# A change to a kernel

A Trainium2 kernel in raw Bass. Each change is traced through the code before it is run; then its result is given, and at the end why.

## The inputs

From the reference program:

~~~python
kernel_name = 'mk_seq_preln_d1_jaxref_r8_38cda3'
_drawn_inputs = setup_inputs
def setup_inputs(seed: int=0):
    np.random.seed(seed)
    _w = jnp.asarray
    def _L0_attn_setup():
        import jax, jax.numpy as jnp
        import numpy as np
        HEADS, D_MODEL, D_V = (16, 128, 64)
        D_K = D_MODEL // HEADS
        key = jax.random.key(seed)
        k1, k2, k3, k4, k5 = jax.random.split(key, 5)
        B, T = (2, 256)
        s = 1.0 / np.sqrt(D_MODEL)
        return {'x': jax.random.normal(k1, (B, T, D_MODEL), dtype=jnp.float32), 'Wq': jax.random.normal(k2, (D_MODEL, HEADS * D_K), dtype=jnp.float32) * s, 'Wk': jax.random.normal(k3, (D_MODEL, HEADS * D_K), dtype=jnp.float32) * s, 'Wv': jax.random.normal(k4, (D_MODEL, HEADS * D_V), dtype=jnp.float32) * s, 'Wo': jax.random.normal(k5, (HEADS * D_V, D_MODEL), dtype=jnp.float32) * (1.0 / np.sqrt(HEADS * D_V))}
    _L0_attn_in = _L0_attn_setup()
    def _L0_ffn_setup():
        import jax, jax.numpy as jnp
        import numpy as np
        NUM_EXPERTS = 8
        EXPERT_CAPACITY = 2.0
        key = jax.random.key(seed)
        k1, k2, k3, k4 = jax.random.split(key, 4)
        B, T, C, H, E = (4, 512, 128, 512, NUM_EXPERTS)
        x = jax.random.normal(k1, (B, T, C), jnp.float32)
        gate_w = jax.random.normal(k2, (C, E), jnp.float32) * 0.02
        w1 = jax.random.normal(k3, (E, C, H), jnp.float32) * 0.02
        w2 = jax.random.normal(k4, (E, H, C), jnp.float32) * 0.02
        return {'x': x, 'gate_w': gate_w, 'w1': w1, 'w2': w2}
    _L0_ffn_in = _L0_ffn_setup()
    _d = {'L0_attn_x': _L0_attn_in['x'], 'L0_attn_Wq': _L0_attn_in['Wq'], 'L0_attn_Wk': _L0_attn_in['Wk'], 'L0_attn_Wv': _L0_attn_in['Wv'], 'L0_attn_Wo': _L0_attn_in['Wo'], 'L0_ffn_gate_w': _L0_ffn_in['gate_w'], 'L0_ffn_w1': _L0_ffn_in['w1'], 'L0_ffn_w2': _L0_ffn_in['w2']}
    _x0 = _d['L0_attn_x']
    _d['L0_attn_x'] = jax.random.normal(jax.random.fold_in(jax.random.key(seed), 1), (16, 256, 128), dtype=_x0.dtype)
    del _x0
    return _d
def setup_inputs(seed=0):
    import zlib
    import numpy as np
    out = dict(_drawn_inputs(seed))
    spreads = {}
    factors = {'L0_ffn_gate_w': 5.358, 'L0_ffn_w1': 4.79, 'L0_ffn_w2': 4.711}
    for name, (base, spread) in spreads.items():
        noise = np.random.default_rng([zlib.crc32(name.encode()), seed]).standard_normal(out[name].shape)
        drawn = base * np.exp(spread * noise) if base else spread * noise
        out[name] = jnp.asarray(drawn.astype(out[name].dtype))
    for name, factor in factors.items():
        out[name] = (out[name] * factor).astype(out[name].dtype)
    return out
~~~

## The kernel

This version passes the check below. Parts that the changes do not touch are left out, as marked.

~~~python
import numpy as np
import concourse.bass as bass
from concourse import mybir
from contextlib import ExitStack
F32 = mybir.dt.float32
F32R = mybir.dt.float32r
BF16 = mybir.dt.bfloat16
U32 = mybir.dt.uint32
ALU = mybir.AluOpType
ACT = mybir.ActivationFunctionType
AX = mybir.AxisListType
P = 128
B, T, D = 16, 256, 128
TB = T // P
H, DK, DV = 16, 8, 64
HG = 4
G = H // HG
ROWS = P // HG
HALF = P // 2
UNITS = B * G
E, FF = 8, 512
CAP = 2 * T // E
# ... lines 23 to 25 left out
RING = 2
# ... lines 27 to 41 left out
def has(index, n):
    return not isinstance(index, int) or 0 <= index < n
def await_count(engine, sem, count):
    if not isinstance(count, int) or count > 0:
        engine.wait_ge(sem, count)
def bcast(ap, axis, n):
    ap = ap.unsqueeze(axis)
    shape = list(ap.shape)
    shape[axis] = n
    return ap.broadcast_to(shape)
def f32(ap):
    return ap.bitcast(F32)
def block_kernel(nc, x, w_q, w_k, w_v, w_o, gate_w, w1, w2, out):
    x_tiles = x.rearrange("b (t p) d -> p (b t) d", p=P)
    out_tiles = out.rearrange("b (t p) d -> p (b t) d", p=P)
    with ExitStack() as ctx:
# ... lines 58 to 61 left out
        def sem(name):
            return ctx.enter_context(nc.semaphore(name))
# ... lines 64 to 89 left out
        is_low = sb("is_low", [P, 2])
        hi_sign = sb("hi_sign", [P, 2])
# ... lines 92 to 105 left out
        with ExitStack() as early:
# ... lines 107 to 109 left out
            k_diag = [k_diag_even, sa("k_diag_odd", [P, G, HG, T], F32R)]
            qT = [sa(f"qT{r}", [P, G, T], F32R) for r in range(RING)]
# ... lines 112 to 114 left out
            v_odd = sa("v_odd", [P, TB, H * DV])
            v_sb = [sa("v_even", [P, TB, H * DV]), v_odd]
            wv_hi = sa("wv_hi", [P, H * DV], F32R)
            wv_lo = sa("wv_lo", [P, H * DV], F32R)
            qk_hi = sa("qk_hi", [P, 2, T], F32R)
            qk_lo = sa("qk_lo", [P, 2, T], F32R)
# ... lines 121 to 129 left out
            wo_sb = sa("wo_sb", [P, H * DV // P, D])
            wv_raw = sa("wv_raw", [P, H * DV])
            xT_hi = [sa(f"xT_hi{r}", [P, T], F32R) for r in range(RING)]
            xT_lo = [sa(f"xT_lo{r}", [P, T], F32R) for r in range(RING)]
            wqk_raw = sa("wqk_raw", [P, 2, H * DK])
            wqk_hi = sa("wqk_hi", [P, 2, H * DK], F32R)
            wqk_lo = sa("wqk_lo", [P, 2, H * DK], F32R)
# ... lines 137 to 149 left out
        q_rows = [nc.dram_tensor(f"q_rows{r}", [H, DK, 4, T], F32).ap() for r in range(RING)]
        k_rows = [nc.dram_tensor(f"k_rows{r}", [H, DK, 4, T], F32).ap() for r in range(RING)]
        tok_rows = nc.dram_tensor("tok_rows", [P, CAP], BF16).ap()
        s0_ps = ps("s0_ps", [P, HG, P])
        s1_ps = ps("s1_ps", [P, HG, T])
        t_ps = [ps(f"t_ps{r}", [P, 512]) for r in range(RING)]
        ctx_ps = ps("ctx_ps", [P, 2, T])
        misc_ps = [ps(f"misc_ps{r}", [P, 512]) for r in range(RING)]
        pick_ps = [misc_ps[0][:, :].rearrange("p (e s) -> p e s", e=E),
                   s0_ps[:, :, :].rearrange("p i (a s) -> p (i a) s", a=2)]
        h_ps = [s1_ps[:, 2 * r:2 * r + 2, :] for r in range(RING)]
        y_ps = t_ps[1][:, :].rearrange("p (q d) -> p q d", q=QB)
        side_ps = t_ps[0]
        out_ps = ctx_ps[:, :, :].rearrange("p t (a d) -> p t a d", a=2)
        last_halves = [to[:, 0:T].rearrange("p (a d) -> p a d", a=2) for to in (misc_ps[1], s1_ps[:, 0, :])]
        last_out_ps = [to.rearrange("p (t a d) -> p t a d", t=TB, a=2)
                       for to in (misc_ps[0][:, :], s0_ps[:, :, :].rearrange("p i q -> p (i q)"),
                                  t_ps[0][:, :], misc_ps[1][:, :])]
        last_place = [half for part in (xin_hi[0], xin_lo[0]) for half in
                      (part[:, 0:EP, :, :].rearrange("p e q s -> p e (q s)"),
# ... lines 170 to 176 stand in the diff
            return out_ps if b < LAST else last_out_ps[b - LAST]
        def place_of(b):
            return place[b % RING][:, :, :] if b < LAST else last_place[b - LAST]
        XPARTS = (0, 1, 4, 8, 12, 16)
        x_loaded = [sem(f"x_loaded{i}") for i in range(len(XPARTS) - 1)]
        wqk_loaded = sem("wqk_loaded")
        wv_loaded = sem("wv_loaded")
        wo_loaded = sem("wo_loaded")
        consts = sem("consts")
        consts2 = sem("consts2")
        zeroed = [sem(f"zeroed{r}") for r in range(RING)]
        halves = sem("halves")
# ... lines 189 to 192 left out
        stats1 = sem("stats1")
        var1_done = sem("var1_done")
        rstd1_done = sem("rstd1_done")
        xn1_ready = sem("xn1_ready")
        xT_done = sem("xT_done")
        xT_hi_done = sem("xT_hi_done")
        xT_ready = sem("xT_ready")
        qk_done = sem("qk_done")
        qk_hi_done = sem("qk_hi_done")
        qk_lo_done = sem("qk_lo_done")
        qk_stored = sem("qk_stored")
        zeroed_own = sem("zeroed_own")
# ... lines 205 to 211 stand in the diff
        v_done = sem("v_done")
        v_ready = sem("v_ready")
        s0_done = sem("s0_done")
        s1_done = sem("s1_done")
        max0 = sem("max0")
        max1 = sem("max1")
        exp0 = sem("exp0")
        exp1 = sem("exp1")
        filled0 = sem("filled0")
        inv0 = sem("inv0")
        inv1 = sem("inv1")
        normed = sem("normed")
# ... lines 224 to 268 left out
        y_lo_ready = sem("y_lo_ready")
        last_y_hi = sem("last_y_hi")
        last_y_ready = sem("last_y_ready")
        last_half_done = sem("last_half_done")
        last_half_added = sem("last_half_added")
        last_half_ready = sem("last_half_ready")
        place_ready = sem("place_ready")
        out_done = sem("out_done")
        out_hi_added = sem("out_hi_added")
        out_ready = sem("out_ready")
        stored = sem("stored")
        QK_STORES = 16 * 4
# ... lines 281 to 290 stand in the diff
            with engine.Fori(2, STATIC // 2) as pair:
                for k in range(2):
                    batch(pair * 2 + k, k)
            for b in range(STATIC, B):
                batch(b, b % 2)
        def at(u, units):
            return isinstance(u, int) and u in units
        block = ctx.enter_context(nc.Block())
        @block.sync
        def _(sp):
            def load_x(i):
                part = slice(XPARTS[i] * TB, XPARTS[i + 1] * TB)
                sp.dma_start(x_all[:, part, :], x_tiles[:, part, :]).then_inc(x_loaded[i], 16)
            def load_rows(b, groups, loaded, heads=range(HG)):
                sp.dma_start(f32(qT[b % RING][:, groups, :]),
                             q_rows[b % RING].rearrange("(j i) d r t -> (i d r) j t", j=G)[:, groups, :]).then_inc(loaded, 16)
                for i in heads:
                    sp.dma_start(f32(k_diag[b % RING][i * ROWS:(i + 1) * ROWS, groups, i, :]),
                                 k_rows[b % RING].rearrange("(j i) d r t -> i (d r) j t", j=G)[i][:, groups, :]).then_inc(loaded, 16)
            w2_parts = w2.rearrange("e (k p) c -> p e k c", p=P)
            load_x(0)
            sp.dma_start(wv_raw[:, :], w_v).then_inc(wv_loaded, 16)
            load_x(1)
            sp.dma_start(wo_sb[:, :, :], w_o.rearrange("(c p) n -> p c n", p=P)).then_inc(wo_loaded, 16)
            sp.dma_start(gate_sb[:, :], gate_w).then_inc(wo_loaded, 16)
            for b in range(B):
                sp.wait_ge(qk_hi_done, b + 1)
# ... lines 318 to 336 stand in the diff
                    load_rows(b, slice(1, G), qk_loaded)
                else:
                    load_rows(b, slice(0, G), qk_loaded)
                if b == 1:
                    for i in range(2, len(XPARTS) - 1):
                        load_x(i)
                if b == 4:
                    sp.dma_start(w1_raw[:, :, :], w1.rearrange("e c h -> c e h")).then_inc(w1_loaded, 16)
                if b == 6:
                    sp.dma_start(w2_first[:, :, :, :], w2_parts[:, 0:EP, :, :]).then_inc(w2_loaded, 16)
            rows = tok_rows.rearrange("(b e) s -> b (e s)", e=E)
            def store_toks(p):
                part = slice(p * HALF, (p + 1) * HALF)
                sp.wait_ge(row_ready[p], 1)
                sp.dma_start(tok_rows[part, :], tok_row[:, :]).then_inc(row_stored, 16)
                sp.wait_ge(row_stored, 16 * (p + 1))
            def load_toks(i):
                await_count(sp, pick_ready, (i - 1) * LB)
                if i < RING:
                    sp.wait_ge(qk_done, B)
                    sp.wait_ge(xT_done, B)
                    sp.wait_ge(wv_lo_done, 1)
                sp.dma_start(toks[i % RING][:, :, :],
                             bcast(rows[i * LB:(i + 1) * LB, :], 0, P)).then_inc(toks_loaded[i], 16)
# ... lines 361 to 363 left out
            sp.wait_ge(ctx_done, UNITS - G)
            sp.dma_start(w2_rest[:, :, :, :], w2_parts[:, EP:E, :, :]).then_inc(w2_loaded, 16)
# ... lines 366 to 370 left out
            with sp.Fori(0, LAST) as b:
                sp.wait_ge(out_ready, b + 1)
                sp.dma_start(out_tiles[:, bass.ds(b * TB, TB), :], x_all[:, bass.ds(b * TB, TB), :]).then_inc(stored, 16)
            for b in range(LAST, B - 1, 2):
                sp.wait_ge(out_ready, b + 1)
                sp.dma_start(out_tiles[:, b * TB:(b + 1) * TB, :], x_all[:, b * TB:(b + 1) * TB, :]).then_inc(stored, 16)
            sp.wait_ge(last_half_ready, 2)
            sp.dma_start(out_tiles[:, B * TB - 1:, :], x_all[:, B * TB - 1:, :]).then_inc(stored, 16)
            sp.wait_ge(stored, 16 * (B + 1))
        @block.gpsimd
        def _(pool):
# ... lines 382 to 404 left out
            def half_products():
                lower, upper = slice(0, HALF), slice(HALF, P)
                for rows, a in ((lower, 0), (upper, 1)):
                    nc.gpsimd.tensor_copy(half_masks[rows, 0, :], causal_halves[rows, a, :])
                    nc.gpsimd.tensor_copy(half_masks[rows, 1, :], causal_halves[rows, a, :])
# ... lines 410 to 422 left out
            def norm1_scale(b):
                pool.wait_ge(stats1, b + 1)
                nc.gpsimd.tensor_tensor(var1[:, :], mv1[:, :, 1], eps_sb[:, :], ALU.add).then_inc(var1_done, 1)
                pool.wait_ge(var1_done, b + 1)
                nc.gpsimd.tensor_tensor(rstd1[:, :], var1[:, :], neg_half[:, :], ALU.pow).then_inc(rstd1_done, 1)
            def norm_scale(b):
                pool.wait_ge(stats2, b + 1)
                nc.gpsimd.tensor_tensor(var2[:, :], mv2[:, :, 1], eps_sb[:, :], ALU.add).then_inc(var2_done, 1)
# ... lines 431 to 436 left out
            def batch(b, par):
                for j in range(G):
# ... lines 439 to 443 left out
                    if has(u, UNITS):
                        pool.wait_ge(inv0, u + 1)
                        await_count(pool, t_done, (u - 1) * 3)
                        nc.gpsimd.tensor_tensor(
                            probn[r][:, 0:HG * P].rearrange("p (i k) -> p i k", i=HG),
                            prob[r][:, 0:HG * P].rearrange("p (i k) -> p i k", i=HG),
                            bcast(inv[:, r, 0, :], 2, P), ALU.mult).then_inc(normed, 1)
                    if has(u, UNITS):
                        pool.wait_ge(inv1, u + 1)
                        nc.gpsimd.tensor_tensor(
                            probn[r][:, HG * P:].rearrange("p (i k) -> p i k", i=HG),
                            prob[r][:, HG * P:].rearrange("p (i k) -> p i k", i=HG),
                            bcast(inv[:, r, 1, :], 2, T), ALU.mult).then_inc(normed, 1)
            mask_shapes()
            norm1_scale(0)
            pool.wait_ge(rstd1_done, 1)
# ... lines 460 to 465 stand in the diff
                                        eps_sb[:, 0:1].broadcast_to([P, HG * T]), 0.0, None, ALU.mult).then_inc(zeroed[1], 1)
            nc.gpsimd.iota(tok_no[:, :], pattern=[[P, TB]], base=0, channel_multiplier=1,
                           allow_small_or_imprecise_dtypes=True).then_inc(numbered, 1)
            nc.gpsimd.iota(col_no[:, :], pattern=[[1, T]], base=0, channel_multiplier=0,
                           allow_small_or_imprecise_dtypes=True).then_inc(numbered, 1)
            batches(pool, batch)
            norm_scale(B - 2)
            for e in range(4):
                split_w1(e)
            norm_scale(B - 1)
            for e in range(4, E):
                split_w1(e)
# ... lines 478 to 483 left out
        def _(act):
            act.dma_start(wqk_raw[:, 0, :], w_q).then_inc(wqk_loaded, 16)
            act.dma_start(wqk_raw[:, 1, :], w_k).then_inc(wqk_loaded, 16)
            act.wait_ge(wqk_loaded, 32)
            for w in range(2):
                nc.scalar.activation(wqk_hi[:, w, :], wqk_raw[:, w, :], ACT.Copy,
                                     scale=(DK ** -0.5 if w == 0 else 1.0)).then_inc(w_hi, 1)
            def zero_keys(r, j, done):
                act.wait_ge(consts, 4)
                nc.scalar.activation(k_diag[r][:, j, :, :].rearrange("p i t -> p (i t)"),
                                     eps_sb[:, 0:1].broadcast_to([P, HG * T]), ACT.Copy, scale=0.0).then_inc(done, 1)
            def repeat_weights():
                act.wait_ge(w_hi, 2)
                for w in range(2):
# ... lines 498 to 503 stand in the diff
            def split_qk(b):
                act.wait_ge(qk_done, b + 1)
                await_count(act, qk_stored, QK_STORES * b)
                nc.scalar.activation(qk_hi[:, :, :], misc_ps[0][:, :].rearrange("p (a t) -> p a t", a=2),
                                     ACT.Copy).then_inc(qk_hi_done, 1)
            def copy_values(w, q, vb, source=misc_ps[0]):
                act.wait_ge(v_done, w + 1)
                await_count(act, ctx_done, w - q - G)
                nc.scalar.activation(v_sb[vb][:, q % 2, (q // 2) * 512:(q // 2 + 1) * 512],
                                     source[:, :], ACT.Copy).then_inc(v_ready, 1)
            def exps(r, block_, scores, keys, first, done):
# ... lines 515 to 518 left out
                last.then_inc(done, 1)
            def copy_turned(w, rm):
                act.wait_ge(t_done, w * 3 + 1)
                await_count(act, ctx_done, w - 1)
                nc.scalar.activation(probT[rm][:, 0:512], t_ps[rm][:, :], ACT.Copy).then_inc(t_act, 1)
            def copy_turned_late(w, rm):
                act.wait_ge(t_done, w * 3 + 2)
                nc.scalar.activation(probT[rm][:, 512:1024], t_ps[1 - rm][:, :], ACT.Copy).then_inc(t_act, 1)
            def copy_xg(b):
                act.wait_ge(xn2_ready, b + 1)
                nc.scalar.activation(xg_hi[:, bass.ds(b * TB, TB), :], xn2[:, :, :], ACT.Copy).then_inc(xg_hi_done, 1)
            def copy_sums(b):
# ... lines 531 to 533 left out
                nc.scalar.activation(xn2[:, :, :].rearrange("p t d -> p (t d)"), misc_ps[1][:, 0:T],
                                     ACT.Copy).then_inc(sums_copied, 1)
            def split_w1(ep):
                pair = slice(2 * ep, 2 * ep + 2)
# ... lines 538 to 541 left out
                nc.scalar.activation(w1_hi[:, pair, :], w1_raw[:, pair, :], ACT.Copy).then_inc(w1_hi_done, 1)
# ... lines 543 to 545 left out
            def copy_xin(b):
# ... lines 547 to 551 left out
                nc.scalar.activation(xin_hi[b // QB % RING][:, :, b % QB, :], pick_ps[b % RING],
                                     ACT.Copy).then_inc(xin_hi_ready, 1)
# ... lines 554 to 557 left out
            def split_y(m):
# ... lines 559 to 563 left out
                nc.scalar.activation(y_parts[m // QB % RING][:, :, m % EP, 0, :], y_sb[m % RING][:, :, :],
                                     ACT.Copy).then_inc(y_hi_ready, 1)
            def batch(b, par):
                for j in range(G):
# ... lines 568 to 573 left out
                    if at(u, (1,)):
                        copy_values(1, 1, 0, misc_ps[1])
# ... lines 576 to 594 left out
                    if j == 2 and has(b - 1, B):
                        copy_sums(b - 1)
                    if j == 1 and has(b - 2, B):
                        copy_xg(b - 2)
                    if at(u, (41,)):
                        weights(0)
                    if at(u, (W1_UNIT,)):
                        split_w1(0)
            repeat_weights()
            split_norms(0, 0)
            zero_keys(0, 0, zeroed_own)
            act.wait_ge(wv_loaded, 16)
# ... lines 607 to 616 stand in the diff
            act.wait_ge(max0, 1)
            exps(0, 0, s0_ps, P, 0, exp0)
            act.wait_ge(max1, 1)
            exps(0, 1, s1_ps, T, HG * P, exp1)
            split_qk(1)
            copy_values(0, 0, 0, misc_ps[1])
            batches(act, batch)
            copy_turned(63, 1)
            copy_xin(2)
            copy_turned_late(63, 1)
            split_w1(1)
            copy_xin(3)
            nc.scalar.activation(holds_gelu[:, :], eps_sb[:, 0:1], ACT.Gelu)
            copy_xg(B - 2)
            for n in range(B + 2):
                for b in GATHERED_AT.get(n, ()):
                    copy_xin(b)
                m = n - 2
                if n < B:
                    if n == 0:
                        act.wait_ge(v_done, UNITS)
                    if n == 1:
                        act.wait_ge(wo_done, UNITS)
                        act.wait_ge(qk_stored, QK_STORES * B)
# ... lines 641 to 669 left out
        def _(dve):
# ... lines 671 to 680 left out
            def norm(dst, src, mv, rstd, done):
                for tb in range(TB):
                    last = nc.vector.tensor_scalar(dst[:, tb, :], src(tb), mv[:, tb, 0:1], rstd[:, tb:tb + 1],
                                                   ALU.subtract, ALU.mult)
                last.then_inc(done, 1)
            def split_qk_weights():
                dve.wait_ge(w_hi, 2)
                nc.vector.scalar_tensor_tensor(out=wqk_lo[:, 0, :], in0=wqk_raw[:, 0, :], scalar=DK ** -0.5,
                                               in1=f32(wqk_hi[:, 0, :]), op0=ALU.mult, op1=ALU.subtract).then_inc(w_lo, 1)
                nc.vector.tensor_tensor(wqk_lo[:, 1, :], wqk_raw[:, 1, :], f32(wqk_hi[:, 1, :]),
                                        ALU.subtract).then_inc(w_lo, 1)
            def sign_copies():
                dve.wait_ge(consts2, 1)
                for w, low in enumerate((ident[:, :].rearrange("p (a l c) -> p a l c", a=HG, l=2)[:, :, 1, :],
                                         ident[:, :].rearrange("p (a l c) -> p a l c", a=2 * HG, l=2)[:, :, 1, :])):
                    nc.vector.tensor_reduce(out=is_low[:, w:w + 1], in_=low, axis=AX.XY, op=ALU.add).then_inc(signs, 1)
                dve.wait_ge(signs, 2)
                nc.vector.tensor_scalar(hi_sign[:, :], is_low[:, :], -2.0, 1.0, ALU.mult, ALU.add).then_inc(signs, 1)
            def repeat_weights():
                dve.wait_ge(w_lo, 2)
                for w in range(2):
                    nc.vector.tensor_copy(own_w_lo[:, w, :].rearrange("p (i r d) -> p i r d", i=HG, r=4),
# ... lines 703 to 722 stand in the diff
                nc.vector.tensor_scalar(k_diag[r][:, j, :, :].rearrange("p i t -> p (i t)"),
                                        eps_sb[:, 0:1].broadcast_to([P, HG * T]), 0.0, None, ALU.mult).then_inc(zeroed[r], 1)
            def norm1(b):
                dve.wait_ge(rstd1_done, b + 1)
                await_count(dve, xT_done, b)
                norm(xn1, lambda tb: x_all[:, b * TB + tb, :], mv1, rstd1, xn1_ready)
            def split_norms(b, par, source=misc_ps[0]):
                dve.wait_ge(xT_hi_done, b + 1)
                nc.vector.tensor_tensor(xT_lo[par][:, :], source[:, 0:T], f32(xT_hi[par][:, :]),
                                        ALU.subtract).then_inc(xT_ready, 1)
            def split_qk(b):
                dve.wait_ge(qk_hi_done, b + 1)
                nc.vector.tensor_tensor(qk_lo[:, :, :], misc_ps[0][:, :].rearrange("p (a t) -> p a t", a=2),
                                        f32(qk_hi[:, :, :]), ALU.subtract).then_inc(qk_lo_done, 1)
            def add_x(b):
                tiles = bass.ds(b * TB, TB)
                if isinstance(b, int) and b == B - 1:
                    dve.wait_ge(wo_done, B * G)
                    source = misc_ps[1][:, 0:T]
                else:
                    dve.wait_ge(sums_turned, b + 1)
                    source = misc_ps[1][:, T:2 * T]
                nc.vector.tensor_tensor(x_all[:, tiles, :], source.rearrange("p (t d) -> p t d", t=TB),
                                        x_all[:, tiles, :], ALU.add).then_inc(x1_ready, 1)
# ... lines 747 to 755 left out
            def copy_gate(b, source):
                dve.wait_ge(gate_done, b + 1)
                nc.vector.tensor_copy(gate_logit[:, bass.ds(b * TB, TB), :],
                                      source[:, 0:TB * E].rearrange("p (t e) -> p t e", t=TB)).then_inc(gate_ready, 1)
            def copy_x2T(b, source):
                dve.wait_ge(x2T_done, b + 1)
                await_count(dve, gate_done, b)
                nc.vector.tensor_copy(xn2T[:, :], source[:, 0:T]).then_inc(x2T_ready, 1)
# ... lines 764 to 772 left out
            def copy_turned(w, rm):
                dve.wait_ge(t_done, w * 3 + 3)
                await_count(dve, ctx_done, w - 1)
                nc.vector.tensor_copy(probT[rm][:, 1024:1536], t_ps[rm][:, :]).then_inc(t_dve, 1)
            def shift_logits(p):
# ... lines 778 to 782 left out
                nc.vector.tensor_tensor(shifted[:, :, :], logits, bcast(neg_top[:, :], 2, E),
                                        ALU.add).then_inc(route[p], 1)
            def softmax(p):
                dve.wait_ge(weight_done[p], 1)
                nc.vector.tensor_reduce(out=total[:, :], in_=shifted[:, :, :], axis=AX.X, op=ALU.add).then_inc(route[p], 1)
# ... lines 788 to 792 left out
                for tb in range(TB):
                    last = nc.vector.tensor_tensor(
                        probs[:, tb, :, :], shifted[:, :, :].rearrange("p (b t) e -> p t b e", t=TB)[:, tb, :, :],
                        bcast(inv_total[:, :].rearrange("p (b t) -> p t b", t=TB)[:, tb, :], 2, E), ALU.mult)
                last.then_inc(route[p], 1)
            def copy_probs(p, source):
                dve.wait_ge(probsT_done[p], 1)
                nc.vector.tensor_copy(left[:, :], source).then_inc(rounds[p], 1)
            def top_round(p, s):
                k, part = s // 3, s % 3
                if part == 0:
                    dve.wait_ge(rounds[p], 2 * k + 1)
                    nc.vector.max(out=top8[:, k, :], in_=left[:, :]).then_inc(rounds[p], 1)
                if part == 1:
                    dve.wait_ge(rounds[p], 2 * k + 2)
                    nc.vector.max_index(top_at[:, k, :], top8[:, k, :], left[:, :]).then_inc(found[p], 1)
                if part == 2:
# ... lines 810 to 812 left out
            def tops(p):
# ... lines 814 to 819 left out
                nc.vector.tensor_copy(tok_twice[:, :, :], bcast(at_, 1, 2)).then_inc(twice_ready[p], 1)
                nc.vector.tensor_copy(prob_twice[:, :, :],
                                      bcast(top8[:, :, :].rearrange("p k s -> p (k s)"), 1, 2)).then_inc(twice_ready[p], 1)
            def slots(p):
                dve.wait_ge(twiceT_done[p], 1)
                for to, at_ in ((slot_tok, T), (slot_prob, T + HALF)):
                    by_pair = side_ps[:, at_:at_ + HALF].rearrange("p (b ep h) -> p h ep b", b=PASS, h=2)
                    for half in range(2):
                        rows = slice(half * CAP, (half + 1) * CAP)
                        nc.vector.tensor_copy(to[rows, :, p * PASS:(p + 1) * PASS],
                                              by_pair[rows, half, :, :]).then_inc(slots_ready[p], 1)
# ... lines 831 to 864 left out
            def add_out(b):
                tiles = slice(b * TB, (b + 1) * TB)
                dve.wait_ge(out_done, b + 1)
                nc.vector.tensor_tensor(x_all[:, tiles, :], out_ps_of(b)[:, :, 0, :], x_all[:, tiles, :],
                                        ALU.add).then_inc(out_hi_added, 1)
                dve.wait_ge(out_hi_added, b + 1)
                nc.vector.tensor_tensor(x_all[:, tiles, :], out_ps_of(b)[:, :, 1, :], x_all[:, tiles, :],
                                        ALU.add).then_inc(out_ready, 1)
            def scale_y(m):
# ... lines 874 to 879 left out
                nc.vector.tensor_tensor(y_sb[m % RING][:, :, :], y_ps, bcast(chances, 2, D), ALU.mult).then_inc(y_ready, 1)
            def last_y():
# ... lines 882 to 884 left out
                nc.vector.tensor_tensor(parts[:, :, EP - 1, 0, :], y_ps, bcast(chances, 2, D), ALU.mult).then_inc(last_y_hi, 1)
                dve.wait_ge(last_y_hi, 1)
                for q in range(QB):
                    nc.vector.scalar_tensor_tensor(out=parts[:, q, EP - 1, 1, :], in0=y_ps[:, q, :], scalar=chances[:, q:q + 1],
                                                   in1=f32(parts[:, q, EP - 1, 0, :]), op0=ALU.mult,
                                                   op1=ALU.subtract).then_inc(last_y_ready, 1)
            def add_last_half(tb):
                tile = x_all[:, (B - 1) * TB + tb, :]
                dve.wait_ge(last_half_done, tb + 1)
                nc.vector.tensor_tensor(tile, last_halves[tb][:, 0, :], tile, ALU.add).then_inc(last_half_added, 1)
                dve.wait_ge(last_half_added, tb + 1)
                nc.vector.tensor_tensor(tile, last_halves[tb][:, 1, :], tile, ALU.add).then_inc(last_half_ready, 1)
            def batch(b, par):
                for j in range(G):
# ... lines 899 to 909 left out
                    if has(u + 2, UNITS) and has(u + 1, UNITS):
                        nc.vector.tensor_copy(s0_ps[:, :, :], bcast(causal[:, :], 1, HG)).then_inc(filled0, 1)
                    if j == 0 and has(b - 3, B):
                        if at(u, (44,)):
                            dve.wait_ge(probsT_done[0], 1)
                        copy_gate(b - 3, misc_ps[0])
                        if at(u, (44,)):
                            copy_probs(0, misc_ps[0][0:HALF, T:2 * T])
# ... lines 918 to 928 left out
                    if j == 1 and has(b - 2, B):
                        copy_x2T(b - 2, misc_ps[0])
# ... lines 931 to 982 left out
            split_norms(1, 1, misc_ps[1])
# ... lines 984 to 987 left out
            nc.vector.tensor_copy(s0_ps[:, :, :], bcast(causal[:, :], 1, HG)).then_inc(filled0, 1)
# ... lines 989 to 1059 left out
                    await_count(dve, out_done, b - 1)
                    placing(b)
            for b in range(LAST, B - 1):
                add_out(b)
            for tb in range(TB):
                add_last_half(tb)
        @block.tensor
        def _(pe):
            pe.wait_ge(consts2, 3)
            def split_product(out_, w_h, w_l, x_h, x_l):
                nc.tensor.matmul(out_, w_h, x_h, start=True, stop=False)
                nc.tensor.matmul(out_, w_h, x_l, start=False, stop=False)
# ... lines 1072 to 1081 stand in the diff
                    last = nc.tensor.transpose(to[:, tb * P:(tb + 1) * P], xn1[:, tb, :], ident[:, :])
                last.then_inc(xT_done, 1)
            def queries_keys(xb):
                for w in range(2):
                    last = split_product(misc_ps[0][:, w * T:(w + 1) * T], wqk_hi[:, w, :], wqk_lo[:, w, :],
                                         xT_hi[xb][:, :], xT_lo[xb][:, :])
                last.then_inc(qk_done, 1)
            def values(q, xb, to=misc_ps[0]):
                toks = slice((q % 2) * P, (q % 2 + 1) * P)
                cols = slice((q // 2) * 512, (q // 2 + 1) * 512)
                split_product(to[:, :], xT_hi[xb][:, toks], xT_lo[xb][:, toks],
                              wv_hi[:, cols], wv_lo[:, cols]).then_inc(v_done, 1)
            def first_scores(q, kb):
                nc.tensor.matmul(s0_ps[:, :, :], qT[kb][:, q, 0:P], k_diag[kb][:, q, :, 0:P], start=False, stop=True,
                                 skip_group_check=True).then_inc(s0_done, 1)
            def second_scores(q, kb):
                tiles = ((slice(0, HALF), 0), (slice(HALF, P), 2))
                for half in range(2):
                    cols = slice(P + half * HALF, P + (half + 1) * HALF)
                    for rows, i in tiles:
                        nc.tensor.matmul(s1_ps[:, i:i + 2, cols], half_rows[rows, half, :],
                                         bcast(half_masks[rows, half, :], 1, 2),
                                         start=(half == 0), stop=False, skip_group_check=True)
                for rows, i in tiles:
                    last = nc.tensor.matmul(s1_ps[:, i:i + 2, :], qT[kb][rows, q, P:T], k_diag[kb][rows, q, i:i + 2, :],
                                            start=False, stop=True, skip_group_check=True)
                last.then_inc(s1_done, 1)
            def turn(w, rm):
# ... lines 1110 to 1112 left out
                for f in range(2):
                    await_count(pe, *((t_act, w * 2) if f == 0 else (t_dve, w)))
                    t = t_ps[rm if f == 0 else 1 - rm][:, :].rearrange("p (i q) -> p i q", i=2)
# ... lines 1116 to 1119 left out
            def turn_last(w, rm):
                pe.wait_ge(t_act, w * 2 + 1)
                q1 = probn[rm][:, HG * P:].rearrange("p (i k) -> p i k", i=HG)
                t = t_ps[rm][:, :].rearrange("p (i q) -> p i q", i=HG)
# ... lines 1124 to 1143 left out
            def project(w, g, r):
                if not (isinstance(w, int) and w >= UNITS - G):
                    for c in range(2):
                        last = nc.tensor.matmul(misc_ps[1][:, 0:T], wo_sb[:, 2 * g + c, :], ctxT[r][:, c, :],
# ... lines 1148 to 1151 left out
                for tb in range(TB):
                    for c in range(2):
                        last = nc.tensor.matmul(misc_ps[1][:, tb * D:(tb + 1) * D], ctxT[r][:, c, tb * P:(tb + 1) * P],
# ... lines 1155 to 1157 left out
            def gate(b, to):
                for tb in range(TB):
                    last = nc.tensor.matmul(to[:, tb * E:(tb + 1) * E], xn2T[:, tb * P:(tb + 1) * P],
                                            gate_sb[:, :], start=True, stop=True)
                last.then_inc(gate_done, 1)
            def turn_norms(b, to):
                for tb in range(TB):
                    last = nc.tensor.transpose(to[:, tb * P:(tb + 1) * P], xn2[:, tb, :], ident[:, :])
                last.then_inc(x2T_done, 1)
            def turn_sums(b):
                pe.wait_ge(sums_copied, b + 1)
                for tb in range(TB):
                    last = nc.tensor.transpose(misc_ps[1][:, T + tb * P:T + (tb + 1) * P], xn2[:, tb, :], ident[:, :])
                last.then_inc(sums_turned, 1)
            def turn_probs(p, to):
                pe.wait_ge(route[p], 5)
                for tb in range(TB):
                    last = nc.tensor.transpose(to[:, tb * P:(tb + 1) * P], probs[:, tb, :, :].rearrange("p b e -> p (b e)"),
# ... lines 1176 to 1182 left out
            def gather(b):
# ... lines 1184 to 1187 left out
                for tb in range(TB):
                    for part in (xg_hi, xg_lo):
                        last = nc.tensor.matmul(pick_ps[b % RING], part[:, b * TB + tb, :], pick[b % RING][:, tb, :],
                                                start=(tb == 0 and part is xg_hi), stop=(tb == TB - 1 and part is xg_lo))
                last.then_inc(pick_done, 1)
            def hidden(n, k):
# ... lines 1194 to 1203 left out
                for c in range(2):
                    at_ = slice((2 * (k % 2) + c) * P, (2 * (k % 2) + c + 1) * P)
                    xh = xin_hi[quarter % RING][:, e, :, :].rearrange("p b s -> p (b s)")
                    xl = xin_lo[quarter % RING][:, e, :, :].rearrange("p b s -> p (b s)")
                    to = h_ps[k % 2][:, c, :]
                    nc.tensor.matmul(to, w1_hi[:, e, at_], xh, start=True, stop=False)
                    nc.tensor.matmul(to, w1_hi[:, e, at_], xl, start=False, stop=False)
                    last = nc.tensor.matmul(to, w1_lo[:, e, at_], xh, start=False, stop=True)
# ... lines 1212 to 1230 left out
                        last = nc.tensor.matmul(out_ps_of(b)[:, tb, :, :], place_of(b)[:, ep, tb * P:(tb + 1) * P],
                                                y_parts[b // QB % RING][:, b % QB, ep, :, :],
                                                start=(ep == 0 and (b < LAST or tb == 0)), stop=(ep == EP - 1),
                                                skip_group_check=b >= LAST)
                return last
            def batch(b, par):
                for j in range(G):
                    u = b * G + j
                    r1, r2, rm = (j + 1) % RING, j % RING, (j + 1) % RING
                    if has(u + 1, UNITS):
                        await_count(pe, exp1, u + 1)
                        second_scores((j + 1) % G, par if j < 3 else 1 - par)
# ... lines 1243 to 1254 stand in the diff
                    if j == 3 and has(b + 2, B):
                        pe.wait_ge(xT_ready, b + 3)
                        await_count(pe, v_ready, u + 2)
                        queries_keys(par)
                    if j == 0 and has(b - 3, B):
                        pe.wait_ge(x2T_ready, b - 2)
                        pe.wait_ge(v_ready, u + 2 if has(u + 1, UNITS) else UNITS)
                        gate(b - 3, misc_ps[0])
                        if at(u, (44,)):
                            turn_probs(0, misc_ps[0][0:HALF, T:2 * T])
                    if has(u - 1, UNITS):
                        turn(u - 1, rm)
                    if j == 1 and has(b - 2, B):
# ... lines 1268 to 1270 left out
                        turn_norms(b - 2, misc_ps[0])
# ... lines 1272 to 1285 left out
                    if has(u + 2, UNITS):
                        if at(u, (2,)):
                            pe.wait_ge(group_loaded, 2 * QK_LOADS)
# ... lines 1289 to 1294 left out
                    if has(u + 2, UNITS):
                        w, q = u + 2, (j + 2) % G
                        xb = par if j < 2 else 1 - par
                        if at(u, (0,)):
                            pe.wait_ge(qk_lo_done, 2)
# ... lines 1300 to 1305 left out
                        if j == 1:
                            await_count(pe, x2T_ready, b - 1 if has(b - 2, B) else 0)
                        if j == 2 and has(b + 2, B):
                            pe.wait_ge(xT_ready, b + 3)
                        if j == 3 and has(b + 2, B):
                            pe.wait_ge(qk_lo_done, b + 3)
                        values(q, xb)
            turn_first_norms(0)
            pe.wait_ge(w_hi, 2)
            pe.wait_ge(w_lo, 2)
            pe.wait_ge(xT_ready, 1)
            queries_keys(0)
# ... lines 1318 to 1323 stand in the diff
            second_scores(0, 0)
            pe.wait_ge(xT_ready, 2)
            pe.wait_ge(qk_lo_done, 1)
            queries_keys(1)
            pe.wait_ge(w_hi, 3)
            pe.wait_ge(wv_lo_done, 1)
            values(0, 0, misc_ps[1])
            pe.wait_ge(group_loaded, QK_LOADS)
            pe.wait_ge(filled0, 1)
            first_scores(1, 0)
            batches(pe, batch)
            turn(63, 1)
# ... lines 1336 to 1429 left out
~~~

## The check

Each version is built for the chip and then run in the instruction-level simulator with its race detector on. The run must end, and the outputs must be finite and agree with the reference within bounds. A version can fail by a data race, a semaphore race, a deadlock, NaN or inf, wrong values, a read of memory that it has not written, or a refusal by the build. The simulator fills memory that was never written with NaN and refuses most reads of bytes that still belong to an earlier tile.

## Change 1, to the kernel above

~~~diff
--- before.py
+++ after.py
@@ -170,7 +170,7 @@
                        part[:, EP:E, :, :].rearrange("p e q s -> p e (q s)"))]
         own_w_hi, own_w_lo = [k_diag[1][:, 0, k, :].rearrange("p (w c) -> p w c", w=2) for k in range(2)]
         own_hi = k_diag[1][:, 0, 2:4, :]
-        own_ps = misc_ps[1][:, :].rearrange("p (w t) -> p w t", w=2)
+        own_ps = [misc_ps[1][:, 0:T], t_ps[0][:, 0:T]]
         def w2_of(e):
             return w2_first[:, e, :, :] if e < EP else w2_rest[:, e - EP, :, :]
         def out_ps_of(b):
@@ -205,7 +205,11 @@
         signs = sem("signs")
         own_w = sem("own_w")
         own_done = sem("own_done")
-        own_hi_done = sem("own_hi_done")
+        own_q_hi_done = sem("own_q_hi_done")
+        own_k_hi_done = sem("own_k_hi_done")
+        own_k_done = sem("own_k_done")
+        own_keys_ready = sem("own_keys_ready")
+        group_stored = sem("group_stored")
         own_ready = sem("own_ready")
         qk_loaded = sem("qk_loaded")
         group_loaded = sem("group_loaded")
@@ -281,10 +285,11 @@
         QK_LOADS = 16 * (1 + HG)
         Q_HI, Q_LO = (0, q_rows, slice(0, 2)), (0, q_rows, slice(2, 4))
         K_HI, K_LO = (1, k_rows, slice(0, 4, 2)), (1, k_rows, slice(1, 4, 2))
-        def store_rows(engine, b, source, rows):
+        def store_rows(engine, b, source, rows, heads=slice(0, H), done=qk_stored):
             w, to, copies = rows
-            engine.dma_start(to[b % RING].rearrange("h d r t -> (h d) r t")[:, copies, :],
-                             bcast(f32(source[:, w, :]), 1, 2)).then_inc(qk_stored, 16)
+            part = slice(heads.start * DK, heads.stop * DK)
+            engine.dma_start(to[b % RING].rearrange("h d r t -> (h d) r t")[part, copies, :],
+                             bcast(f32(source[part, w, :]), 1, 2)).then_inc(done, 16)
         def batches(engine, batch):
             for b in range(4):
                 batch(b, b % 2)
@@ -318,19 +323,27 @@
                 await_count(sp, qk_loaded, QK_LOADS * (b - 1))
                 if b in (2, 3):
                     sp.wait_ge(group_loaded, QK_LOADS * (b - 1))
-                store_rows(sp, b, qk_hi, Q_HI)
-                if b > 0:
+                if b == 0:
+                    group, rest = slice(HG, 2 * HG), slice(2 * HG, H)
+                    store_rows(sp, b, qk_hi, K_HI, group, group_stored)
+                    sp.wait_ge(qk_lo_done, b + 1)
+                    store_rows(sp, b, qk_lo, K_LO, group, group_stored)
+                    for source, rows in ((qk_hi, Q_HI), (qk_hi, K_HI), (qk_lo, Q_LO), (qk_lo, K_LO)):
+                        store_rows(sp, b, source, rows, rest)
+                    sp.wait_ge(group_stored, QK_STORES)
+                    sp.wait_ge(zeroed[b], 1)
+                    load_rows(b, slice(1, 2), group_loaded)
+                else:
+                    store_rows(sp, b, qk_hi, Q_HI)
                     store_rows(sp, b, qk_hi, K_HI)
-                sp.wait_ge(qk_lo_done, b + 1)
-                store_rows(sp, b, qk_lo, Q_LO)
-                if b > 0:
+                    sp.wait_ge(qk_lo_done, b + 1)
+                    store_rows(sp, b, qk_lo, Q_LO)
                     store_rows(sp, b, qk_lo, K_LO)
                 sp.wait_ge(qk_stored, QK_STORES * (b + 1))
                 if b < RING:
                     sp.wait_ge(zeroed[b], 3 + b)
                 await_count(sp, s1_done, G * (b - 1))
                 if b == 0:
-                    load_rows(b, slice(1, 2), group_loaded)
                     load_rows(b, slice(2, G), qk_loaded)
                 elif b == 1:
                     load_rows(b, slice(0, 1), group_loaded)
@@ -460,6 +473,7 @@
             half_products()
             norm1_scale(1)
             pool.wait_ge(w_hi, 3)
+            pool.wait_ge(own_ready, 1)
             nc.gpsimd.tensor_tensor(wv_lo[:, :], wv_raw[:, :], f32(wv_hi[:, :]), ALU.subtract).then_inc(wv_lo_done, 1)
             for j in range(2, G):
                 nc.gpsimd.tensor_scalar(k_diag[1][:, j, :, :].rearrange("p i t -> p (i t)"),
@@ -498,6 +512,16 @@
                     nc.scalar.activation(own_w_hi[:, w, :].rearrange("p (i r d) -> p i r d", i=HG, r=4),
                                          bcast(f32(wqk_hi[:, w, 0:HG * DK]).rearrange("p (i d) -> p i d", i=HG), 2, 4),
                                          ACT.Copy).then_inc(own_w, 1)
+            def split_own_keys():
+                act.wait_ge(own_done, 1)
+                act.wait_ge(signs, 3)
+                nc.scalar.activation(own_hi[:, 1, :], own_ps[1], ACT.Copy, scale=hi_sign[:, 1:2]).then_inc(own_k_hi_done, 1)
+            def own_keys():
+                act.wait_ge(own_k_done, 1)
+                for i in range(2, HG):
+                    rows = slice(i * ROWS, (i + 1) * ROWS)
+                    last = nc.scalar.activation(k_diag[0][rows, 0, i, :], f32(own_hi[rows, 1, :]), ACT.Copy)
+                last.then_inc(own_keys_ready, 1)
             def split_norms(b, par, source=misc_ps[0]):
                 act.wait_ge(xT_done, b + 1)
                 nc.scalar.activation(xT_hi[par][:, :], source[:, 0:T], ACT.Copy).then_inc(xT_hi_done, 1)
@@ -607,10 +631,13 @@
             nc.scalar.activation(wv_hi[:, :], wv_raw[:, :], ACT.Copy).then_inc(w_hi, 1)
             split_qk(0)
             act.wait_ge(qk_hi_done, 1)
-            store_rows(act, 0, qk_hi, K_HI)
+            store_rows(act, 0, qk_hi, Q_HI, slice(HG, 2 * HG), group_stored)
+            split_own_keys()
             act.wait_ge(qk_lo_done, 1)
-            store_rows(act, 0, qk_lo, K_LO)
+            store_rows(act, 0, qk_lo, Q_LO, slice(HG, 2 * HG), group_stored)
+            own_keys()
             zero_keys(0, 3, zeroed[0])
+            act.wait_ge(own_keys_ready, 1)
             act.wait_ge(own_ready, 1)
             zero_keys(1, 0, zeroed[1])
             split_norms(1, 1, misc_ps[1])
@@ -703,20 +730,20 @@
                                           bcast(wqk_lo[:, w, 0:HG * DK].rearrange("p (i d) -> p i d", i=HG), 2, 4)
                                           ).then_inc(own_w, 1)
             def split_own():
-                dve.wait_ge(own_done, 1)
+                dve.wait_ge(own_done, 2)
                 dve.wait_ge(signs, 3)
-                for w in range(2):
-                    nc.vector.tensor_scalar(own_hi[:, w, :], own_ps[:, w, :], hi_sign[:, w:w + 1], None,
-                                            ALU.mult).then_inc(own_hi_done, 1)
-                dve.wait_ge(own_hi_done, 2)
+                nc.vector.tensor_scalar(own_hi[:, 0, :], own_ps[0], hi_sign[:, 0:1], None, ALU.mult).then_inc(own_q_hi_done, 1)
+                dve.wait_ge(own_k_hi_done, 1)
+                nc.vector.scalar_tensor_tensor(out=own_hi[:, 1, :], in0=own_ps[1], scalar=is_low[:, 1:2],
+                                               in1=f32(own_hi[:, 1, :]), op0=ALU.mult, op1=ALU.add).then_inc(own_k_done, 1)
+                dve.wait_ge(own_q_hi_done, 1)
+                nc.vector.scalar_tensor_tensor(out=qT[0][:, 0, :], in0=own_ps[0], scalar=is_low[:, 0:1],
+                                               in1=f32(own_hi[:, 0, :]), op0=ALU.mult, op1=ALU.add)
+                dve.wait_ge(own_k_done, 1)
                 dve.wait_ge(zeroed_own, 1)
-                nc.vector.scalar_tensor_tensor(out=qT[0][:, 0, :], in0=own_ps[:, 0, :], scalar=is_low[:, 0:1],
-                                               in1=f32(own_hi[:, 0, :]), op0=ALU.mult, op1=ALU.add)
-                for i in range(HG):
+                for i in range(2):
                     rows = slice(i * ROWS, (i + 1) * ROWS)
-                    last = nc.vector.scalar_tensor_tensor(out=k_diag[0][rows, 0, i, :], in0=own_ps[rows, 1, :],
-                                                          scalar=is_low[rows, 1:2], in1=f32(own_hi[rows, 1, :]),
-                                                          op0=ALU.mult, op1=ALU.add)
+                    last = nc.vector.tensor_copy(k_diag[0][rows, 0, i, :], f32(own_hi[rows, 1, :]))
                 last.then_inc(own_ready, 1)
             def zero_keys(r, j):
                 dve.wait_ge(consts, 4)
@@ -1072,10 +1099,9 @@
                 return nc.tensor.matmul(out_, w_l, x_h, start=False, stop=True)
             def own_queries_keys():
                 pe.wait_ge(own_w, 4)
-                for w in range(2):
-                    last = split_product(own_ps[:, w, :], own_w_hi[:, w, :], own_w_lo[:, w, :],
-                                         xT_hi[0][:, :], xT_lo[0][:, :])
-                last.then_inc(own_done, 1)
+                for w in (1, 0):
+                    split_product(own_ps[w], own_w_hi[:, w, :], own_w_lo[:, w, :],
+                                  xT_hi[0][:, :], xT_lo[0][:, :]).then_inc(own_done, 1)
             def turn_first_norms(b, to=misc_ps[0]):
                 pe.wait_ge(xn1_ready, b + 1)
                 for tb in range(TB):
@@ -1243,12 +1269,12 @@
                     if at(u, (0,)):
                         pe.wait_ge(v_ready, 1)
                         values(1, 0, misc_ps[1])
-                    if j == 3 and has(b - 1, B):
-                        turn_sums(b - 1)
                     if has(u - 2, UNITS):
                         w, g = u - 2, (j - 2) % G
                         vb = par if j >= 2 else 1 - par
                         contexts(w, g, vb, r2)
+                    if j == 3 and has(b - 1, B):
+                        turn_sums(b - 1)
                     if j == 2 and has(b + 2, B):
                         await_count(pe, v_ready, u + 2)
                         turn_first_norms(b + 2)
@@ -1318,6 +1344,7 @@
             own_queries_keys()
             nc.tensor.matmul(s0_ps[:, :, :], ident_bf[:, :], bcast(causal[:, :], 1, HG), start=True, stop=True)
             pe.wait_ge(own_ready, 1)
+            pe.wait_ge(own_keys_ready, 1)
             first_scores(0, 0)
             turn_first_norms(1, misc_ps[1])
             pe.wait_ge(halves, 10)
~~~

### Trace

1. The hunks, in order.
- `own_ps` becomes two areas: `misc_ps[1][:, 0:T]` for queries, `t_ps[0][:, 0:T]` for keys.
- `own_hi_done` is replaced by `own_q_hi_done`, `own_k_hi_done`, `own_k_done` and `own_keys_ready`; `group_stored` is new.
- `store_rows` gains `heads` and `done`.
- The sync engine's b == 0 branch stores heads 4 to 7 on `group_stored` and heads 8 to 15 on `qk_stored`, and loads group 1 early.
- Pool waits for `own_ready` before `wv_lo`.
- ScalarE gains `split_own_keys` and `own_keys`; its startup stores become the Q parts of heads 4 to 7.
- VectorE's `split_own` is rewritten.
- TensorE's `own_queries_keys` goes w = 1 then 0, one increment each; it gains a wait for `own_keys_ready`; in `batch`, `turn_sums` moves behind `contexts`.

2. Counts and rows of the new stores. With HG = 4 and DK = 8, `slice(HG, 2 * HG)` gives partitions 32:64, and `slice(2 * HG, H)` gives 64:128. `group_stored` receives 16 from sync K_HI, 16 from sync K_LO, 16 from ScalarE Q_HI and 16 from ScalarE Q_LO, which is 64 = QK_STORES. `qk_stored` receives four stores of `rest`, also 64. The load with `slice(1, 2)` under "(j i)" reads heads 4..7 and the load with `slice(2, G)` reads 8..15. Heads 0..3 are computed on chip, so their rows are never loaded for b = 0. The coverage is complete.

3. Can `sp.wait_ge(zeroed[b], 1)` be met by the wrong increment? ScalarE's `zero_keys(0, 3, zeroed[0])` follows `own_keys`, which waits for `own_k_done` from VectorE. The VectorE calls of `zero_keys` for `k_diag[0]` lie in left-out lines. If the one for j = 1 precedes `split_own`, the first increment is unique. The printed lines do not decide this, so it stays open.

4. Arithmetic of the own keys. ScalarE writes `own_hi[:, 1, :]` = round(sign * ps). VectorE adds `is_low * ps` in place. A high row keeps round(ps), and a low row becomes ps − round(ps). The old code produced the same. VectorE copies rows 0:64 and ScalarE copies rows 64:128, each 32 partitions at a time from starts 0, 32, 64 and 96. The values agree.

5. PSUM banks. TensorE writes `t_ps[0]` first and raises `own_done` to 1, and ScalarE then reads that bank while TensorE writes `misc_ps[1]`. VectorE reads `misc_ps[1]` after `own_done` 2, and reads `t_ps[0]` after `own_k_hi_done`. No bank is held by two engines. `turn_first_norms(1, misc_ps[1])` follows `pe.wait_ge(own_ready, 1)`, which VectorE raises after all its reads.

6. Overwrite of `k_diag[1][:, 0]`, which holds `own_hi`. ScalarE's `zero_keys(1, 0, zeroed[1])` follows both `own_keys_ready` and `own_ready`, so both readers have finished. ScalarE's `own_keys` writes `k_diag[0][rows, 0]` over its own earlier `zero_keys(0, 0, zeroed_own)`. In between, it waits for `qk_hi_done` 1, which its own later instruction raises, and its queue is strict FIFO. This is closed.

7. Is there a cycle? ScalarE waits for `own_done` 1 and `signs` 3, raises `own_k_hi_done`, waits for `qk_lo_done`, stores, then waits for `own_k_done`. VectorE waits for `own_done` 2, then `own_k_hi_done`, and raises `own_k_done` without needing anything later from ScalarE. Wherever VectorE's `split_qk(0)` stands, before or after `split_own`, ScalarE's wait for `qk_lo_done` can be met. Pool's new wait for `own_ready` precedes `wv_lo_done`, which TensorE needs only after its own wait for `own_ready`. No cycle appears.

8. Who protects `qk_hi` and `qk_lo` while batch 0's stores read them? The next writer is ScalarE's `split_qk(1)`: `act.wait_ge(qk_done, b + 1)`, then `await_count(act, qk_stored, QK_STORES * b)`, which is `qk_stored` ≥ 64, then a write of all 128 partitions of `qk_hi`. Before the change the four batch 0 stores, sync's two and ScalarE's two, all raised `qk_stored`, so 64 meant every read of both buffers was finished. Now 64 is reached by the four `rest` stores alone. The four stores of partitions 32:64 raise `group_stored`, and its only wait is `sp.wait_ge(group_stored, QK_STORES)`.

9. Does sync's wait order ScalarE some other way? Sync issues the `rest` stores before it waits for `group_stored`, so `qk_stored` can reach 64 with group stores in flight. The DMA pages of the Trainium skill say completion is not FIFO per issuing engine, and that only the full count shows that a DMA's data has all landed. Two of the group stores are on ScalarE's queue, while all `rest` stores are on sync's, so even queue order could not relate those.

10. Is there an indirect chain before `split_qk(1)`? ScalarE's startup waits after its Q_HI group store, `qk_stored` apart, are `own_done`, `signs`, `qk_lo_done`, `own_k_done`, `consts`, `own_keys_ready`, `own_ready`, `xT_done` 2, `max0`, `max1` and `qk_done` 2. The last comes from TensorE's `queries_keys(1)`, gated by `xT_ready` 2 and `qk_lo_done` 1. TensorE's `pe.wait_ge(group_loaded, QK_LOADS)`, which would imply that the group stores are done, stands after `queries_keys(1)` and `values(0, 0, ...)`. The scores behind `max0` and `max1` use group 0 from `own_ready` and `own_keys_ready`, without any load. `group_stored` is declared by this change and no other hunk waits for it. ScalarE's write of `qk_hi[32:64]` for batch 1 is therefore unordered with the Q_HI store (ScalarE queue) and the K_HI store (sync queue) of batch 0.

11. The same question arises for `qk_lo`. VectorE's `split_qk(1)` itself waits for `qk_hi_done` 2 only. VectorE's startup waits before it lie partly in left-out lines, so its order with the Q_LO and K_LO group stores' reads of partitions 32:64 stays open.

12. Later trips. For b = 1 the four full stores raise `qk_stored` to 128, and `split_qk(2)` waits for 128, so the pattern is whole again. By b = 2 sync has passed its wait for `group_stored`. The hole exists only at the passage from batch 0 to batch 1.

13. `turn_sums` now follows `contexts`. It reads `xn2` and writes `misc_ps[1][:, T:]`. The deadlock question depends on left-out waits inside `contexts` and `copy_sums`, so nothing is claimed.

14. Weighing. The missing order on `qk_hi` is in the printed lines and holds in the structure on every schedule, so a race detector should report it even if timing keeps the values right. The `zeroed[0]` question is weaker, since it rests on unseen lines. Hangs and wrong arithmetic were not found. The forecast is a data race between batch 0's group stores and the batch 1 split.

Verdict before the run: it fails with a data race (chance of passing: 7 in 100).

### Result

The version failed with a data race.

~~~text
RaceCondition: Single-core race (core 0)
WRITE(qk_hi) without proper synchronization with prior op READ(qk_hi) that updates group_stored to 32, but this WRITE only waited on group_stored >= 16. The prior op is SDMA packets on HWDGE queue of Activation (qActDynamicHW) engines 0,1,2,3,4,5,6,7,8,9,10,11,12,13,14,15 (#2 on engine 0).
Prior Instruction I-878 : ACT DMACopy wait:S[qk_hi_done]>=1 out=[dt.float32@q_rows0_set+32768:[[1024, 32], [256, 2], [1, 256]]] in=[dt.float32@qk_hi_set+16384:[[512, 32], [0, 2], [1, 256]]] queue=qActDynamicHW mode=Copy oob_is_err=True cce_op=AluOpType.bypass single_packet=False ant_dge_precooked=True  update:S[group_stored]+=16
Current Instruction I-907 : ACT Activation wait:S[qk_stored]>=64 out=[dt.float32r@qk_hi_set:[[512, 128], [1, 512]]] in=[dt.float32@misc_ps0_set:[[512, 128], [1, 512]], 0, 1, 0] func=ActivationFunctionType.Copy  update:S[qk_hi_done]++1
~~~

## Trying a fix

Steps 8 to 10 found it: I-878 is ScalarE's `Q_HI` store, raising `group_stored` to 32; I-907 is `split_qk(1)`, whose `qk_stored` 64 comes from the `rest` stores alone and does not cover I-878. ScalarE needs all 64 of `group_stored` first; VectorE then inherits that through `qk_hi_done`.

~~~diff
--- before.py
+++ after.py
@@ -646,4 +646,5 @@
             act.wait_ge(max1, 1)
             exps(0, 1, s1_ps, T, HG * P, exp1)
+            act.wait_ge(group_stored, QK_STORES)
             split_qk(1)
             copy_values(0, 0, 0, misc_ps[1])
~~~

The count 64 contains every increment of `group_stored`, so all four reads of partitions 32:64 end before either split buffer is rewritten. Both ScalarE stores are issued earlier, and sync's two need only the first splits, so the wait adds no cycle. The main remaining risk is step 3: `zeroed[0]` at 1 is safe only if VectorE's left-out zeroing of group 1 likely comes before `split_own`. The moved `turn_sums` is a smaller risk. Chance of passing: 82 in 100.

The patched version passed the check.

The run confirms that a wait for the whole of `group_stored` closes the race; the patched version was not run on a chip. The patch cures the fault. ScalarE's queue, `copy_values(0, 0, 0, misc_ps[1])` included, now holds until the four group stores are done. The forecast's order for `zeroed[0]` was a guess at left-out lines, and its "only if" is too strict: zeroing of group 1 that VectorE does after `split_own` but before its `split_qk(0)` would serve as well, since ScalarE waits for `qk_lo_done` before `zero_keys(0, 3, zeroed[0])`. The pass proves neither that guess nor the moved `turn_sums` as a hunk tested alone.

## Why change 1 failed

Nothing orders DMAs of two issuing queues: the Trainium skill's DMA page gives the completion semaphore at its full count as the order to rely on. Before the change all four batch 0 stores, ScalarE's two included, raised `qk_stored`, so its count covered every reader of both buffers. A chip is exposed too: batch 1 rows could reach batch 0's DRAM rows (not run).

The trace in hindsight. Steps 8 to 10 decided it for ScalarE's Q_HI store. Steps 8 to 10 go too far with sync's K_HI and K_LO stores. The `rest` stores follow them on the sync queue, and 32 and 64 partitions both spread over 16 engines. In one ring a later packet's write, its semaphore increment included, comes after an earlier packet's read, so the full `qk_stored` count already covers those two reads. The order that the message grants on `group_stored` likely comes from there.

The doubt in step 3 about `sp.wait_ge(zeroed[b], 1)` rested on left-out lines. The patched version keeps that wait unchanged and the check accepts it. The same holds for step 13's moved `turn_sums`, left open over unseen waits.

To carry over. When a change moves some DMA stores of a buffer to a new semaphore, find every wait on the old one that guarded the buffer's next write, and check that each moved store's read is still ordered before that write, by a wait on the new semaphore or by another order that holds, since the old count can now be reached without its increment.
